# Tensor-engine order in the decoder layer's trip: the transposes of the quantised cross-attention input relative to the cross-attention output turn and the cross value projection

A Trainium2 kernel in raw Bass, reviewed for correctness before it was run.

## The reference

~~~python
import numpy as np
import jax
import jax.numpy as jnp
def _softmax(x, axis=-1):
    return jax.nn.softmax(x, axis=axis)
def _gelu(x):
    return jax.nn.gelu(x, approximate=True)
def _silu(x):
    return jax.nn.silu(x)
def _sigmoid(x):
    return jax.nn.sigmoid(x)
def _layernorm(x, axis=-1, eps=1e-05):
    m = jnp.mean(x, axis=axis, keepdims=True)
    v = jnp.var(x, axis=axis, keepdims=True)
    return (x - m) / jnp.sqrt(v + eps)
def _scatter_add(tgt, idx, src, axis=0):
    return tgt.at[idx].add(src)
def _segment_sum(src, seg, n):
    return jax.ops.segment_sum(src, seg, n)
kernel_name = 'mk_decoder_preln_d1_seqx_r4_5abea3'
def setup_inputs(seed: int=0):
    np.random.seed(seed)
    _w = jnp.asarray
    def _rec_inputs():
        import jax
        import jax.numpy as jnp
        _rk = jax.random.key(seed)
        x = -0.0003929 + 0.9999 * jax.random.normal(jax.random.fold_in(_rk, 1), (32, 128, 512), jnp.float32)
        _lenS = 128 - jax.random.randint(jax.random.fold_in(_rk, 7), (32,), 0, max(1, 128 // 4) + 1, jnp.int32)
        _lenS2 = 128 - jax.random.randint(jax.random.fold_in(_rk, 8), (32,), 0, max(1, 128 // 4) + 1, jnp.int32)
        _ctx_2048P = jax.random.normal(jax.random.fold_in(_rk, 11), (32, 16, 512), jnp.float32)
        _ctx_2048c = jax.random.dirichlet(jax.random.fold_in(_rk, 511), 0.3 * jnp.ones((16,), jnp.float32), (32, 128))
        _ctx_2048t = jnp.einsum('bsk,bkd->bsd', _ctx_2048c, _ctx_2048P)
        _ctx_2048t = _ctx_2048t * jax.lax.rsqrt(jnp.mean(jnp.square(_ctx_2048t)) + 1e-12) * 0.953939
        ctx_2048 = -0.000514642 + 1.00011 * (_ctx_2048t + 0.3 * jax.random.normal(jax.random.fold_in(_rk, 611), (32, 128, 512), jnp.float32))
        return (x, ctx_2048)
    x, ctx_2048 = _rec_inputs()
    def _L0_attn_setup():
        import jax, jax.numpy as jnp
        import numpy as np
        B, T, E, H = (2, 512, 512, 16)
        D = E // H
        ROPE_BASE = 10000.0
        def _rope(x):
            t, d = (x.shape[-2], x.shape[-1])
            j = jnp.arange(d // 2, dtype=x.dtype)
            thetas = ROPE_BASE ** (-2.0 * j / d)
            m = jnp.arange(1, t + 1, dtype=x.dtype)
            ang = m[:, None] * thetas[None, :]
            C = jnp.concatenate([ang, ang], axis=-1)
            x_rot = jnp.concatenate([-x[..., d // 2:], x[..., :d // 2]], axis=-1)
            return x * jnp.cos(C) + x_rot * jnp.sin(C)
        key = jax.random.key(seed)
        ks = jax.random.split(key, 9)
        s = 1.0 / np.sqrt(E)
        return {'x': jax.random.normal(ks[0], (B, T, E), jnp.float32), 'Wq': jax.random.normal(ks[1], (E, E), jnp.float32) * s, 'bq': jax.random.normal(ks[2], (E,), jnp.float32) * s, 'Wk': jax.random.normal(ks[3], (E, E), jnp.float32) * s, 'bk': jax.random.normal(ks[4], (E,), jnp.float32) * s, 'Wv': jax.random.normal(ks[5], (E, E), jnp.float32) * s, 'bv': jax.random.normal(ks[6], (E,), jnp.float32) * s, 'Wo': jax.random.normal(ks[7], (E, E), jnp.float32) * s, 'bo': jax.random.normal(ks[8], (E,), jnp.float32) * s}
    _L0_attn_all = _L0_attn_setup()
    _L0_attn_in = {k: v for k, v in _L0_attn_all.items() if k in ('Wq', 'bq', 'Wk', 'bk', 'Wv', 'bv', 'Wo', 'bo')}
    del _L0_attn_all
    def _L0_xattn_setup():
        import jax, jax.numpy as jnp
        import numpy as np
        NUM_HEADS = 16
        def _qdq(x):
            s = jnp.maximum(jnp.max(jnp.abs(x), axis=-1, keepdims=True) / 127.0, 1e-08)
            return jnp.clip(jnp.round(x / s), -127.0, 127.0) * s
        key = jax.random.key(seed)
        ks = jax.random.split(key, 8)
        B, N, M, D = (2, 1024, 128, 512)
        w_std = 0.02
        return {'x': jax.random.normal(ks[0], (B, N, D), jnp.float32), 'cond': jax.random.normal(ks[1], (B, M, D), jnp.float32), 'wq': jax.random.normal(ks[2], (D, D), jnp.float32) * w_std, 'bq': jax.random.normal(ks[3], (D,), jnp.float32) * w_std, 'wkv': jax.random.normal(ks[4], (2 * D, D), jnp.float32) * w_std, 'bkv': jax.random.normal(ks[5], (2 * D,), jnp.float32) * w_std, 'wp': jax.random.normal(ks[6], (D, D), jnp.float32) * w_std, 'bp': jax.random.normal(ks[7], (D,), jnp.float32) * w_std}
    _L0_xattn_all = _L0_xattn_setup()
    _L0_xattn_in = {k: v for k, v in _L0_xattn_all.items() if k in ('wq', 'bq', 'wkv', 'bkv', 'wp', 'bp')}
    del _L0_xattn_all
    def _L0_ffn_setup():
        import jax, jax.numpy as jnp
        import numpy as np
        B, S, H = (2, 256, 512)
        E, K, F = (64, 8, 192)
        CAP = 128
        key = jax.random.key(seed)
        k1, k2, k3, k4, k5 = jax.random.split(key, 5)
        scale_h = 1.0 / np.sqrt(H)
        scale_f = 1.0 / np.sqrt(F)
        return {'hidden_states': jax.random.normal(k1, (B, S, H), jnp.float32), 'router_w': jax.random.normal(k2, (E, H), jnp.float32) * scale_h, 'w_gate': jax.random.normal(k3, (E, H, F), jnp.float32) * scale_h, 'w_up': jax.random.normal(k4, (E, H, F), jnp.float32) * scale_h, 'w_down': jax.random.normal(k5, (E, F, H), jnp.float32) * scale_f}
    _L0_ffn_all = _L0_ffn_setup()
    _L0_ffn_in = {k: v for k, v in _L0_ffn_all.items() if k in ('router_w', 'w_gate', 'w_up', 'w_down')}
    del _L0_ffn_all
    return {'x': x, 'ctx_2048': ctx_2048, 'L0_attn_Wq': _L0_attn_in['Wq'], 'L0_attn_bq': _L0_attn_in['bq'], 'L0_attn_Wk': _L0_attn_in['Wk'], 'L0_attn_bk': _L0_attn_in['bk'], 'L0_attn_Wv': _L0_attn_in['Wv'], 'L0_attn_bv': _L0_attn_in['bv'], 'L0_attn_Wo': _L0_attn_in['Wo'], 'L0_attn_bo': _L0_attn_in['bo'], 'L0_xattn_wq': _L0_xattn_in['wq'], 'L0_xattn_bq': _L0_xattn_in['bq'], 'L0_xattn_wkv': _L0_xattn_in['wkv'], 'L0_xattn_bkv': _L0_xattn_in['bkv'], 'L0_xattn_wp': _L0_xattn_in['wp'], 'L0_xattn_bp': _L0_xattn_in['bp'], 'L0_ffn_router_w': _L0_ffn_in['router_w'], 'L0_ffn_w_gate': _L0_ffn_in['w_gate'], 'L0_ffn_w_up': _L0_ffn_in['w_up'], 'L0_ffn_w_down': _L0_ffn_in['w_down']}
def reference(x, ctx_2048, L0_attn_Wq, L0_attn_bq, L0_attn_Wk, L0_attn_bk, L0_attn_Wv, L0_attn_bv, L0_attn_Wo, L0_attn_bo, L0_xattn_wq, L0_xattn_bq, L0_xattn_wkv, L0_xattn_bkv, L0_xattn_wp, L0_xattn_bp, L0_ffn_router_w, L0_ffn_w_gate, L0_ffn_w_up, L0_ffn_w_down):
    import jax
    import jax.numpy as jnp
    def _L0_attn_ref(x, Wq, bq, Wk, bk, Wv, bv, Wo, bo):
        import jax, jax.numpy as jnp
        import numpy as np
        B, T, E, H = (2, 512, 512, 16)
        D = E // H
        ROPE_BASE = 10000.0
        def _rope(x):
            t, d = (x.shape[-2], x.shape[-1])
            j = jnp.arange(d // 2, dtype=x.dtype)
            thetas = ROPE_BASE ** (-2.0 * j / d)
            m = jnp.arange(1, t + 1, dtype=x.dtype)
            ang = m[:, None] * thetas[None, :]
            C = jnp.concatenate([ang, ang], axis=-1)
            x_rot = jnp.concatenate([-x[..., d // 2:], x[..., :d // 2]], axis=-1)
            return x * jnp.cos(C) + x_rot * jnp.sin(C)
        b, t, e = x.shape
        def proj(W, bias):
            y = jnp.einsum('bte,fe->btf', x, W) + bias
            return y.reshape(b, t, H, D).transpose(0, 2, 1, 3)
        q = _rope(proj(Wq, bq))
        k = _rope(proj(Wk, bk))
        v = proj(Wv, bv)
        scale = jnp.sqrt(jnp.asarray(D, x.dtype))
        att = jnp.einsum('bhqd,bhkd->bhqk', q, k) / scale
        causal = jnp.tril(jnp.ones((t, t), bool))
        att = jnp.where(causal, att, -jnp.inf)
        att = jax.nn.softmax(att, axis=-1)
        y = jnp.einsum('bhqk,bhkd->bhqd', att, v)
        y = y.transpose(0, 2, 1, 3).reshape(b, t, e)
        y = jnp.einsum('bte,fe->btf', y, Wo) + bo
        return y
    def _L0_xattn_ref(x, cond, wq, bq, wkv, bkv, wp, bp):
        import jax, jax.numpy as jnp
        import numpy as np
        NUM_HEADS = 16
        def _qdq(x):
            s = jnp.maximum(jnp.max(jnp.abs(x), axis=-1, keepdims=True) / 127.0, 1e-08)
            return jnp.clip(jnp.round(x / s), -127.0, 127.0) * s
        B, N, C = x.shape
        M = cond.shape[1]
        H = NUM_HEADS
        Dh = C // H
        q = _qdq(x) @ _qdq(wq).T + bq
        kv = cond @ wkv.T + bkv
        k, v = jnp.split(kv, 2, axis=-1)
        q = q.reshape(B, N, H, Dh)
        k = k.reshape(B, M, H, Dh)
        v = v.reshape(B, M, H, Dh)
        scale = 1.0 / np.sqrt(Dh)
        attn = jax.nn.softmax(jnp.einsum('bnhd,bmhd->bhnm', q, k) * scale, axis=-1)
        o = jnp.einsum('bhnm,bmhd->bnhd', attn, v).reshape(B, N, C)
        out = _qdq(o) @ _qdq(wp).T + bp
        return out
    def _L0_ffn_ref(hidden_states, router_w, w_gate, w_up, w_down):
        import jax, jax.numpy as jnp
        import numpy as np
        B, S, H = (2, 256, 512)
        E, K, F = (64, 8, 192)
        CAP = 128
        b, s, h = hidden_states.shape
        T = b * s
        xf = hidden_states.reshape(T, h)
        logits = xf @ router_w.T
        scores = jax.nn.softmax(logits.astype(jnp.float32), axis=-1)
        topk_w, topk_idx = jax.lax.top_k(scores, K)
        topk_w = topk_w / (topk_w.sum(axis=-1, keepdims=True) + 1e-20)
        slot_expert = topk_idx.reshape(-1)
        slot_token = jnp.repeat(jnp.arange(T), K)
        onehot = jax.nn.one_hot(slot_expert, E, dtype=jnp.int32)
        pos = (jnp.cumsum(onehot, axis=0) * onehot).sum(-1) - 1
        valid = pos < CAP
        dest = jnp.where(valid, slot_expert * CAP + pos, E * CAP)
        buf = jnp.zeros((E * CAP + 1, h), xf.dtype).at[dest].set(xf[slot_token])
        xb = buf[:E * CAP].reshape(E, CAP, h)
        gate = jnp.einsum('ech,ehf->ecf', xb, w_gate)
        up = jnp.einsum('ech,ehf->ecf', xb, w_up)
        hmid = jax.nn.silu(gate) * up
        yb = jnp.einsum('ecf,efh->ech', hmid, w_down).reshape(E * CAP, h)
        yb = jnp.concatenate([yb, jnp.zeros((1, h), yb.dtype)], axis=0)
        slot_out = yb[dest] * topk_w.reshape(-1)[:, None].astype(yb.dtype)
        out = jnp.zeros((T, h), yb.dtype).at[slot_token].add(slot_out)
        return out.reshape(b, s, h)
    x = x + _L0_attn_ref(_layernorm(x, axis=-1), L0_attn_Wq, L0_attn_bq, L0_attn_Wk, L0_attn_bk, L0_attn_Wv, L0_attn_bv, L0_attn_Wo, L0_attn_bo)
    x = x + _L0_xattn_ref(_layernorm(x, axis=-1), ctx_2048, L0_xattn_wq, L0_xattn_bq, L0_xattn_wkv, L0_xattn_bkv, L0_xattn_wp, L0_xattn_bp)
    x = x + _L0_ffn_ref(_layernorm(x, axis=-1), L0_ffn_router_w, L0_ffn_w_gate, L0_ffn_w_up, L0_ffn_w_down)
    return x
_drawn_inputs = setup_inputs
def setup_inputs(seed=0):
    import zlib
    import numpy as np
    out = dict(_drawn_inputs(seed))
    spreads = {}
    factors = {'L0_attn_bq': 3.982,
     'L0_attn_bk': 6.271,
     'L0_xattn_wq': 4.79,
     'L0_xattn_bq': 64.0,
     'L0_xattn_bkv': 3.452}
    for name, (base, spread) in spreads.items():
        noise = np.random.default_rng([zlib.crc32(name.encode()), seed]).standard_normal(out[name].shape)
        drawn = base * np.exp(spread * noise) if base else spread * noise
        out[name] = jnp.asarray(drawn.astype(out[name].dtype))
    for name, factor in factors.items():
        out[name] = (out[name] * factor).astype(out[name].dtype)
    return out
~~~

## The kernel before

This version passed the check below.

Parts that the change does not touch are left out, as marked.

~~~python
from contextlib import ExitStack
import numpy as np
import concourse.bass as bass
from concourse import mybir
F32 = mybir.dt.float32
F32R = mybir.dt.float32r
BF16 = mybir.dt.bfloat16
U32 = mybir.dt.uint32
ALU = mybir.AluOpType
ACT = mybir.ActivationFunctionType
AX_X = mybir.AxisListType.X
P = 128
B = 32
D = 512
KT = D // P
H = 16
DH = D // H
NG = 4
GH = H // NG
E = 64
TOPK = 8
CAP = 128
F = 192
FT = F - P
HALF = D // 2
ROW = D + 2 * E
TOKENS = B * P
SLOTS = E * CAP
NOWHERE = 2 * SLOTS
SCALE = float(DH) ** -0.5
LN_EPS = 1e-5
ROUND = 1.5 * 2.0 ** 23
QMAX = 127.0
MASKED = -1e30
N_INIT = 7
RING = 16
NROWS = 8
# ... lines 38 to 54 left out
def layer(nc, x, ctxT_in, qT_w, kT_w, vT_w, oT_w, xkT_w, xvT_w, xq_w, xp_w, biases, vb, xkb, xvb, ob, xbq, xbp, routerT,
          w_gate, w_up, w_down, cos_t, sin_t, ident_f, causal, prior, slot0, out):
    routed = nc.dram_tensor("routed", (SLOTS, ROW), F32).ap()
    st = ExitStack()
    def sb(name, shape, dt=F32):
        return st.enter_context(nc.sbuf_tensor(name, shape, dt))
    def sem(name):
        return st.enter_context(nc.semaphore(name))
    with st:
        bank = st.enter_context(nc.psum_tensor("bank", [P, 8, 512], F32))
# ... lines 65 to 111 left out
        W = {}
        with ExitStack() as attention_only:
            def early(name, shape, dt=F32):
                return attention_only.enter_context(nc.sbuf_tensor(name, shape, dt))
# ... lines 116 to 150 left out
        SMALL_AT = [0]
# ... lines 152 to 206 left out
        STAGE = [probs, probsT] + [t[:, :].rearrange("p (g n) -> p g n", g=KT) for t in (wide_a, wide_b)]
        N_CONST = 12
# ... lines 209 to 379 left out
        def _(pe):
# ... lines 381 to 414 left out
                        own = slice(j * DH, (j + 1) * DH)
                        last = pe.matmul(bank[:, b, i * P:(i + 1) * P], q[own, i, :], keys[own, i, :],
                                         start=not masked, stop=not masked or i == NG - 1)
                        if i == NG - 1:
                            last.then_inc(done, 1)
            def turn_probs(b, g, done):
                for j in range(GH):
                    last = pe.transpose(bank[:, b, j * P:(j + 1) * P], probs[:, g, j * P:(j + 1) * P], idf[:, :])
                last.then_inc(done, 1)
            def weigh_turned(b, g, values, done):
                for i in range(NG):
                    h = i * GH + g
                    last = pe.matmul(bank[i * DH:(i + 1) * DH, b, g * P:(g + 1) * P], values[:, h * DH:(h + 1) * DH],
                                     probsT[:, g, i * P:(i + 1) * P], start=True, stop=True)
                last.then_inc(done, 1)
            def router_logits(b):
                for t in range(KT):
                    last = pe.matmul(bank[:, b, 0:E], x3T[:, t * P:(t + 1) * P], router_w[:, t, :],
                                     start=(t == 0), stop=(t == KT - 1))
                last.then_inc(p_log, 1)
            def count_positions(b):
                pe.matmul(bank[:, b, E:2 * E], before[:, :], chosen[:, :], start=True, stop=False)
                pe.matmul(bank[:, b, E:2 * E], ones_b[:, :], chosen_before[:, :], start=False,
                          stop=True).then_inc(p_pos, 1)
            def turn_keys(m):
                if isinstance(m, int):
                    reached(pe, d_rope, m, 5, 5)
                reached(pe, a_xpT, m - 2, 4, 1)
                turn(4, roped[:, D:2 * D], p_kT)
            def positions(m):
                reached(pe, d_r1, m, 11, 10)
                count_positions(6)
            def weigh_cross_1(m):
                reached(pe, a_xpT, m, 4, 3)
                weigh_turned(5, 1, xv_sb, p_xpv)
            def turn_queries(m):
                if isinstance(m, int):
                    reached(pe, d_x1, m - 1, 1, 1)
                reached(pe, a_xpT, m - 2, 4, 4)
                turn(2, roped[:, 0:D], p_qT)
            def turn_x(m):
                if isinstance(m, int):
                    reached(pe, d_ln["self"], m, 7, 7)
                turn(1, xn, p_xT)
            def weigh_cross_3(m):
                weigh_turned(5, 3, xv_sb, p_xpv)
            def weigh_cross_0(m):
                if isinstance(m, int):
                    reached(pe, a_xpT, m, 4, 4)
                weigh_turned(5, 0, xv_sb, p_xpv)
            def weigh_cross_2(m):
                weigh_turned(5, 2, xv_sb, p_xpv)
            def turn_cross_keys(m):
                reached(pe, e_xk, m, 1, 1)
                turn(0, xk_sb, p_xkT)
            def self_scores(m):
                reached(pe, e_qT, m, 1, 1)
                reached(pe, d_r2, m - 3, 6, 6)
                scores((2, 6, 3, 7), qT, kT, True, p_s)
            def turn_cross_attention(m):
                reached(pe, e_oT, m, 1, 1)
                turn(4, xatt, p_xo)
            def cross_values_b(m):
                reached(pe, e_xkT, m, 1, 1)
                project(0, cT_hi, cT_lo, "xv", 1, True, False).then_inc(p_xv, 1)
            def turn_quantised_x(m):
                reached(pe, d_q8, m, 5, 5)
                turn_bf16(5, xq8, p_q8T)
            def cross_values_c(m):
                project(0, cT_hi, cT_lo, "xv", 2, False, False).then_inc(p_xv, 1)
            def cross_values_a(m):
                project(0, cT_hi, cT_lo, "xv", 0, False, True).then_inc(p_xv, 1)
            def queries_a(m):
                reached(pe, a_xT, m, 1, 1)
                reached(pe, d_xatt, m - 3, 2, 2)
                project(4, xT_hi, xT_lo, "q", 0, True, False).then_inc(p_q, 1)
            def keys_a(m):
                reached(pe, a_q8T, m - 2, 1, 1)
                project(5, xT_hi, xT_lo, "k", 0, True, False).then_inc(p_k, 1)
            def turn_probs_1(m):
                reached(pe, d_norm, m, 8, 2)
                reached(pe, a_exp, m, 4, 2)
                turn_probs(3, 1, p_pT)
            def cross_queries(m):
                if isinstance(m, int):
                    reached(pe, a_q8T, m, 1, 1)
                project_int8(1, xq8T, xq_wT, p_cq)
            def queries_b(m):
                project(4, xT_hi, xT_lo, "q", 1, False, False).then_inc(p_q, 1)
            def turn_quantised_o(m):
                reached(pe, d_o8, m, 5, 5)
                reached(pe, a_exp, m + 2, 4, 3)
                turn_bf16(2, xo8, p_o8T)
            def keys_b(m):
                project(5, xT_hi, xT_lo, "k", 1, False, False).then_inc(p_k, 1)
            def turn_cross_queries(m):
                reached(pe, a_cq, m, 1, 1)
                turn(1, cq, p_cqT)
            def cross_output(m):
                reached(pe, a_o8T, m, 1, 1)
                reached(pe, e_xv, m + 1, 1, 1)
                project_int8(0, xo8T, xp_wT, p_xp)
            def turn_probs_2(m):
                reached(pe, d_norm, m, 8, 4)
                turn_probs(6, 2, p_pT)
            def turn_probs_0(m):
                if isinstance(m, int):
                    reached(pe, a_pT, m, 4, 1)
                reached(pe, d_norm, m, 8, 6)
                turn_probs(3, 0, p_pT)
            def queries_c(m):
                if isinstance(m, int):
                    reached(pe, d_xT, m, 1, 1)
                project(4, xT_hi, xT_lo, "q", 2, False, True).then_inc(p_q, 1)
            def cross_scores(m):
                reached(pe, e_cqT, m, 1, 1)
                reached(pe, d_x2, m - 1, 2, 2)
                scores((2, 0, 7, 1), cqT, xkT, False, p_xs)
            def turn_probs_3(m):
                reached(pe, d_norm, m, 8, 8)
                reached(pe, a_pT, m, 4, 2)
                turn_probs(6, 3, p_pT)
            def weigh_1(m):
                reached(pe, a_pT, m, 4, 3)
                weigh_turned(3, 1, v_sb, p_pv)
            def keys_c(m):
                project(5, xT_hi, xT_lo, "k", 2, False, True).then_inc(p_k, 1)
            def weigh_3(m):
                reached(pe, a_pT, m, 4, 4)
                weigh_turned(3, 3, v_sb, p_pv)
            def weigh_2(m):
                weigh_turned(3, 2, v_sb, p_pv)
            def weigh_0(m):
                weigh_turned(3, 0, v_sb, p_pv)
            def values_a(m):
                project(6, xT_hi, xT_lo, "v", 0, True, False).then_inc(p_v, 1)
            def values_b(m):
                project(6, xT_hi, xT_lo, "v", 1, False, False).then_inc(p_v, 1)
            def output_b(m):
                reached(pe, a_aT, m, 1, 1)
                project(2, attT_hi, attT_lo, "o", 1, True, False).then_inc(p_o, 1)
            def values_c(m):
                project(6, xT_hi, xT_lo, "v", 2, False, True).then_inc(p_v, 1)
            def output_a(m):
                project(2, attT_hi, attT_lo, "o", 0, False, False).then_inc(p_o, 1)
            def turn_normed(m):
                reached(pe, d_aT, m + 2, 1, 1)
                reached(pe, a_normed, m, 1, 1)
                turn(3, row_of(m)[:, 0:D], p_x3T)
            def output_c(m):
                if isinstance(m, int):
                    reached(pe, d_aT, m, 1, 1)
                project(2, attT_hi, attT_lo, "o", 2, False, True).then_inc(p_o, 1)
            def turn_cross_probs_1(m):
                if isinstance(m, int):
                    reached(pe, a_xexp, m, 4, 2)
                turn_probs(0, 1, p_xpT)
            def logits(m):
                reached(pe, a_x3T, m, 1, 1)
                router_logits(3)
            def turn_cross_probs_2(m):
                reached(pe, d_rope, m + 2, 5, 5)
                if isinstance(m, int):
                    reached(pe, a_xexp, m, 4, 3)
                turn_probs(4, 2, p_xpT)
            def cross_keys_a(m):
                reached(pe, g_cT, m, 2, 1)
                project(7, cT_hi, cT_lo, "xk", 0, True, False).then_inc(p_xk, 1)
            def turn_cross_probs_0(m):
                reached(pe, d_x1, m + 1, 1, 1)
                turn_probs(2, 0, p_xpT)
            def turn_cross_probs_3(m):
                reached(pe, a_xexp, m, 4, 4)
                turn_probs(5, 3, p_xpT)
            def cross_keys_c(m):
                reached(pe, g_cT, m, 2, 2)
                project(7, cT_hi, cT_lo, "xk", 2, False, False).then_inc(p_xk, 1)
            def cross_keys_b(m):
                project(7, cT_hi, cT_lo, "xk", 1, False, True).then_inc(p_xk, 1)
            def body(cur):
                if has(cur - 2):
                    turn_keys(cur - 2)
                if has(cur - 5):
                    positions(cur - 5)
                if has(cur - 2):
                    turn_queries(cur - 2)
                if has(cur - 1):
                    turn_x(cur - 1)
                if has(cur - 4):
                    weigh_cross_1(cur - 4)
                if has(cur - 4):
                    weigh_cross_3(cur - 4)
                if has(cur - 4):
                    weigh_cross_0(cur - 4)
                if has(cur - 4):
                    weigh_cross_2(cur - 4)
                if has(cur - 3):
                    turn_cross_keys(cur - 3)
                if has(cur - 2):
                    self_scores(cur - 2)
                if has(cur - 4):
                    turn_cross_attention(cur - 4)
                if has(cur - 3):
                    cross_values_b(cur - 3)
                if has(cur - 3):
                    turn_quantised_x(cur - 3)
                if has(cur - 3):
                    cross_values_c(cur - 3)
                if has(cur - 3):
                    cross_values_a(cur - 3)
                if has(cur - 1):
                    queries_a(cur - 1)
                if has(cur - 1):
                    keys_a(cur - 1)
                if has(cur - 2):
                    turn_probs_1(cur - 2)
                if has(cur - 3):
                    cross_queries(cur - 3)
                if has(cur - 1):
                    queries_b(cur - 1)
                if has(cur - 4):
                    turn_quantised_o(cur - 4)
                if has(cur - 1):
                    keys_b(cur - 1)
                if has(cur - 3):
                    turn_cross_queries(cur - 3)
                if has(cur - 4):
                    cross_output(cur - 4)
                if has(cur - 2):
                    turn_probs_2(cur - 2)
                if has(cur - 2):
                    turn_probs_0(cur - 2)
                if has(cur - 1):
                    queries_c(cur - 1)
                if has(cur - 3):
                    cross_scores(cur - 3)
                if has(cur - 2):
                    turn_probs_3(cur - 2)
                if has(cur - 1):
                    keys_c(cur - 1)
                if has(cur - 2):
                    weigh_1(cur - 2)
                if has(cur - 2):
                    weigh_3(cur - 2)
                if has(cur - 2):
                    weigh_2(cur - 2)
                if has(cur - 2):
                    weigh_0(cur - 2)
                if has(cur - 1):
                    values_a(cur - 1)
                if has(cur - 1):
                    values_b(cur - 1)
                if has(cur - 2):
                    output_b(cur - 2)
                if has(cur - 1):
                    values_c(cur - 1)
                if has(cur - 2):
                    output_a(cur - 2)
                if has(cur - 4):
                    turn_normed(cur - 4)
                if has(cur - 2):
                    output_c(cur - 2)
                if has(cur - 3):
                    turn_cross_probs_1(cur - 3)
                if has(cur - 4):
                    logits(cur - 4)
                if has(cur - 3):
                    turn_cross_probs_2(cur - 3)
                if has(cur - 2):
                    cross_keys_a(cur - 2)
                if has(cur - 3):
                    turn_cross_probs_0(cur - 3)
                if has(cur - 3):
                    turn_cross_probs_3(cur - 3)
                if has(cur - 2):
                    cross_keys_c(cur - 2)
                if has(cur - 2):
                    cross_keys_b(cur - 2)
            def turn_quantised_weights():
                pe.wait_ge(s_lo_dve, len(weights_in))
                pe.wait_ge(s_vspread, 1)
                project(7, attT_hi, attT_lo, "o", 0, True, False)
                project(7, attT_hi, attT_lo, "o", 1, False, False)
                project(7, attT_hi, attT_lo, "o", 2, False, True).then_inc(s_wT, 1)
                for n, staged in enumerate((roped[:, :], packed[:, :])):
                    pe.wait_ge(s_wprep, n + 1)
                    if n == 1:
                        pe.wait_ge(s_wTr, 1)
                    src = staged.bitcast(BF16).rearrange("p (g n) -> p g n", g=KT)
                    for t in range(KT):
                        for g in range(KT):
                            last = pe.transpose(bank_bf16(t)[:, g * P:(g + 1) * P],
                                                src[:, g, t * P:(t + 1) * P], idb[:, :])
                    last.then_inc(s_wT, 1)
                pe.wait_ge(s_wprep, 3)
                pe.wait_ge(s_att, 1)
                for g in range(KT):
                    last = pe.matmul(bank[:, 7, g * P:(g + 1) * P], ones_f, xn2[:, g * P:(g + 1) * P],
                                     start=True, stop=True)
                last.then_inc(s_wT, 1)
            pe.wait_ge(s_ident, 16)
            body(1)
            pe.wait_ge(s_lo_dve, 3)
            pe.wait_ge(s_init, N_INIT)
            body(2)
            turn_quantised_weights()
            pe.wait_ge(s_const, 16 * N_CONST)
            pe.wait_ge(s_wTr, 3)
            for cur in range(3, 7):
                body(cur)
            with pe.Fori(7, B + 1) as cur:
                body(cur)
            for cur in range(B + 1, B + 6):
                body(cur)
            def turn_rows(n, k, use):
                until(pe, s_rows[k % NROWS], use * 32)
                until(pe, m_xTc, n - 2)
                for t in range(KT):
                    last = pe.transpose(bank[:, k % 2, t * P:(t + 1) * P], rows[k % NROWS][:, t:D:KT], idf[:, :])
                last.then_inc(m_xT, 1)
            def gate_up(n, k, use):
                until(pe, m_xTc, n)
                until(pe, s_ring[k], use * 96)
                until(pe, m_h, n - 2)
                for t in range(KT):
                    last = pe.matmul(bank[:, 2 + k % 2, 0:2 * F], rowsT[k % 2][:, t * P:(t + 1) * P],
                                     w_gu[k][:, :, t, :], start=(t == 0), stop=(t == KT - 1))
                last.then_inc(m_gu, 1)
            def down(n, k):
                until(pe, m_hTc, n)
                until(pe, m_dlo, n)
                until(pe, m_y, nth(n - 2, 2, 2))
                parts = ((hiddenT_hi, dn_hi), (hiddenT_hi, dn_lo), (hiddenT_lo, dn_hi))
                for c in range(2):
                    cols = slice(c * HALF, (c + 1) * HALF)
                    for part, (lhsT, rhs) in enumerate(parts):
                        pe.matmul(bank[:, half_bank(c, k), cols], lhsT[k % 2][:, 0:P], rhs[k % 2][0][:, cols],
                                  start=(part == 0), stop=False)
                for c in range(2):
                    own, cols = slice(c * FT, (c + 1) * FT), slice(c * HALF, (c + 1) * HALF)
                    for part, (lhsT, rhs) in enumerate(parts):
                        last = pe.matmul(bank[:, half_bank(c, k), cols], lhsT[k % 2][own, P:2 * P],
                                         rhs[k % 2][1][own, :], start=False, stop=(part == 2))
                last.then_inc(m_down, 1)
            def turn_hidden(n, k):
                until(pe, m_h, n)
                until(pe, m_hTc, n - 2)
                for u in range(2):
                    last = pe.transpose(bank[:, 4 + k % 2, u * P:(u + 1) * P], hidden[k % 2][:, u * P:(u + 1) * P],
                                        idf[:, :])
                last.then_inc(m_hT, 1)
            def step(n, k, j):
                if not isinstance(n, int) or n >= 3:
                    gate_up(n - 2, (k - 2) % RING, j + 1 if k >= 2 else j)
                if not isinstance(n, int) or n >= 4:
                    down(n - 3, (k - 3) % RING)
                turn_rows(n, k, j * (RING // NROWS) + (k // NROWS + 1))
                if not isinstance(n, int) or n >= 3:
                    turn_hidden(n - 2, (k - 2) % RING)
            for k in range(RING):
                step(k + 1, k, 0)
            with pe.Fori(1, E // RING) as j:
                for k in range(RING):
                    step(j * RING + (k + 1), k, j)
            for n in (E - 1, E):
                gate_up(n, (n - 1) % RING, E // RING)
                down(n - 1, (n - 2) % RING)
                turn_hidden(n, (n - 1) % RING)
            down(E, RING - 1)
        @block.scalar
        def _(act):
            def copy(dst, src, done):
                act.activation(dst, src, ACT.Copy).then_inc(done, 1)
            def exponentials(b, g, done, negated, total=None):
                for j in range(GH):
                    h = g * GH + j
                    last = act.activation(probs[:, g, j * P:(j + 1) * P], bank[:, b, j * P:(j + 1) * P], ACT.Exp,
                                          bias=negated[:, h:h + 1],
                                          **({"accum_out": total[:, h:h + 1]} if total is not None else {}))
                last.then_inc(done, 1)
            def cross_exp_1(m):
                reached(act, d_xmax, m, 4, 2)
                exponentials(0, 1, a_xexp, xnegmax, xsums)
            def ffn_normed(m):
                reached(act, d_ln["ffn"], m, 7, 7)
                if not spare(m):
                    reached(act, s_scatter, rows_free(m), 128, 128)
                act.activation(row_of(m)[:, 0:D], x2[:, :], ACT.Identity, scale=ln["ffn"]["r"], bias=ffn_shift).then_inc(a_normed, 1)
            def cross_exp_2(m):
                reached(act, d_xmax, m, 4, 3)
                exponentials(7, 2, a_xexp, xnegmax, xsums)
            def copy_normed(m):
                reached(act, p_x3T, m, 1, 1)
                copy(x3T[:, :], bank[:, 3, :], a_x3T)
            def cross_exp_3(m):
                if isinstance(m, int):
                    reached(act, d_xmax, m, 4, 4)
                exponentials(1, 3, a_xexp, xnegmax, xsums)
            def copy_values(m):
                if isinstance(m, int):
                    reached(act, p_v, m, 3, 3)
                copy(v_sb[:, :], bank[:, 6, :], e_v)
            def router_exp(m):
                reached(act, d_r1, m, 11, 1)
                act.activation(router[:, 0, :], bank[:, 3, 0:E], ACT.Exp, bias=l_max, accum_out=e_sum).then_inc(a_rexp, 1)
            def copy_cross_probs_2(m):
# ... lines 821 to 1524 left out
def tables():
# ... lines 1526 to 1529 left out
    return {
# ... lines 1531 to 1536 left out
        "slot0": np.tile(np.float32(NOWHERE) - CAP * np.arange(E, dtype=np.float32), (P, 1)).astype(np.float32),
    }
def kernel(**inputs):
# ... lines 1540 to 1557 left out
    args = {k: nc.dram_tensor(f"in_{k}", v.shape, mybir.dt.from_np(v.dtype), kind="ExternalInput").ap()
            for k, v in arrays.items()}
    out = nc.dram_tensor("out", (B + 1, P, D), F32, kind="ExternalOutput").ap()
# ... lines 1561 to 1564 left out
~~~

## The change

The layer is a software pipeline in which one trip of `body(cur)` works on several tiles of 128 tokens at different stages. The change lets the tensor engine issue `turn_quantised_x(cur - 3)` right after the self-attention scores, ahead of `turn_cross_attention(cur - 4)` and `cross_values_b(cur - 3)`. The quantised rows then reach the cross-query path sooner, and the engine has transposes to run while the turned cross attention is being copied out. Every stage keeps its own semaphore waits and its bank.

~~~diff
--- before.py
+++ after.py
@@ -611,14 +611,14 @@
                 if has(cur - 3):
                     turn_cross_keys(cur - 3)
                 if has(cur - 2):
                     self_scores(cur - 2)
+                if has(cur - 3):
+                    turn_quantised_x(cur - 3)
                 if has(cur - 4):
                     turn_cross_attention(cur - 4)
                 if has(cur - 3):
                     cross_values_b(cur - 3)
-                if has(cur - 3):
-                    turn_quantised_x(cur - 3)
                 if has(cur - 3):
                     cross_values_c(cur - 3)
                 if has(cur - 3):
                     cross_values_a(cur - 3)
~~~

## The check

The check is the build for the chip, then a run in the instruction-level simulator with its race detector on. The run must end, and the outputs must be finite and agree with the reference within bounds. The ways it can end:

A. it passes
B. a data race: two accesses to the same memory (SBUF, PSUM or DRAM) that nothing orders, a PSUM bank conflict among them
C. a semaphore race: a wait that different increments can meet, or an increment or clear that is not ordered with a wait and can change what the wait sees
D. deadlock or hang: instructions wait on each other for ever, whether the build finds the cycle, the simulator stops, or the run times out
E. NaN or inf turns up in an output or on the way
F. wrong values: finite, but they differ from the reference by more than the check allows
G. a read of memory that was never written or still holds another tile's data, or an access out of bounds
H. the build refuses the kernel: no space, an operand or instruction that the hardware rules do not allow, or a check of the builder such as low-precision accumulation
I. the chip stops the program with an error

## The review, before the run

The arithmetic and the increment counts do not change. `p_q8T`, `p_xo` and `p_xv` get the same increments per tile. Only the order of three tensor-engine blocks differs, so the questions are which waits used to stand in front of the moved block, and whether its own wait can still be met.

**Bank 5, in trip order**
- `weigh_cross_1/3/0/2(cur - 4)` write it through `weigh_turned(5, …)`, giving the turned cross attention.
- A copy then takes it to `xatt` and counts `e_oT`. This is inferred: `turn_cross_attention` waits `reached(pe, e_oT, m, 1, 1)` and then turns `xatt` into bank 4.
- `turn_quantised_x(cur - 3)` overwrites bank 5 with `turn_bf16(5, xq8, p_q8T)`.
- `keys_a(cur - 1)` writes it after `reached(pe, a_q8T, m - 2, 1, 1)`, which is tile cur-3.
- `turn_cross_probs_3(cur - 3)` writes it behind the `d_rope` wait in `turn_cross_probs_2`.

The second-to-third step is the doubtful one. The moved block waits only on `reached(pe, d_q8, m, 5, 5)`, which says `xq8` of tile cur-3 is ready. It says nothing direct about bank 5.

Before the change, the release of bank 5 came from `turn_cross_attention`'s `e_oT` wait for tile cur-4, earlier in the same queue. That wait now comes after the overwrite.

**Concrete case: cur = 5, the first trip with both stages**
- The engine writes tile 1's cross attention into bank 5, then runs `turn_cross_keys(2)` and `self_scores(3)`.
- It then transposes `xq8` of tile 2 into bank 5 once `d_q8` has five counts for tile 2.
- None of the waits between (`e_xk` of tile 2, `e_qT` of tile 3 and, in later trips, `d_r2`) names the copy of tile 1 out of bank 5.
- The same pairing holds in each `Fori` trip.

**Can `d_q8` imply the copy?** It can if the `e_oT` copy runs on the Vector engine ahead of tile cur-3's fifth quantisation step, or if that step waits on something later than the copy. The producer of `e_oT` is not shown. The visible `e_` producer, `copy_values` with `e_v`, is on the Scalar engine. Quantisation follows the cross layer norm of x1 and needs nothing from tile cur-4's cross attention. With the copy on the Scalar engine, a PSUM read and a tensor-engine write of the same bank and partitions are unordered. The Trainium skill's "PSUM — Partial Sum Buffer" lists such a pair as a collision that the hardware does not arbitrate.

**Deadlock**
- The new order needs `d_q8(cur - 3)` before `p_xo(cur - 4)`.
- If the Vector engine did `d_xatt(cur - 4)` ahead of that quantisation, the two would wait on each other.
- `queries_a` still waits unconditionally on `d_xatt` of tile cur-4 after the `d_q8` wait, while many implied waits are limited to `isinstance(m, int)`. That suggests `d_xatt` follows `d_q8`.
- `p_xv` cannot close a cycle through a wait for a tile's third count: its last two increments were already after the moved block.

**Found safe**
- Bank 4: `turn_keys` precedes `self_scores`, whose `e_qT` wait is unmoved, and `queries_a` keeps its `d_xatt` wait.
- Bank 0: `cross_values_b` keeps `e_xkT` and still precedes parts c and a, so `start` and `stop` stay in order.
- Bank 5 afterwards: `keys_a` still waits on `a_q8T`.
- Bank 5 in the first trips, before any cross attention exists: `turn_keys` waits on `d_rope`.
- `xq8`: the `d_q8` wait moved with the block.
- Shapes, dtypes, space and numerics are untouched.

The least trusted place is `turn_quantised_x`, which writes bank 5 without a wait on `e_oT`. A detector should report the pair even if timing happened to keep the values right.

Chances: A 26%, B 59%, C 1%, D 8%, E 1%, F 3%, G 1%, H 0.5%, I 0.5%.

Forecast: B.

## The result

The version failed with a data race.

~~~text
PsumBankConflict: PSUM bank conflict (core 0): PE WRITE(bank) and the earlier Activation READ(bank) both use PSUM bank 5, partitions 0-31, and nothing orders them: the earlier instruction is Activation instruction #102 and engine PE is only synchronized with Activation instructions through #101. Two engines may not access one 2048-byte PSUM bank within the same 32-partition quadrant at the same time, reads included and whether or not their bytes overlap (here partitions 0-127 on Activation and 0-127 on PE): the bank is one single-ported RAM per partition and the hardware does not arbitrate. On trn2 the NEFF runs to completion and NRT reports TRAINIUM_NC_ERROR_TYPE_PSUM_COLLISION (NRT_EXEC_COMPLETED_WITH_ERR, code 1004), a colliding read can return corrupted data and a colliding Activation or DVE write is mostly dropped; measured for every pairing of a PE write, an Activation read or write and a DVE read or write in one block, clean across quadrants and across banks. Order the two with a semaphore wait, or put them on different banks. (neuron-cc's scheduler fences such pairs, in a pass concourse does not run; Tile serializes the accesses to each PSUM bank.)
Prior Instruction I-4282 : ACT Activation wait:S[pe_xpv]>=4 out=[dt.float32@xatt_set:[[512, 128], [1, 512]]] in=[dt.float32@bank_set+2560:[[4096, 128], [1, 512]], 0, 1, 0] func=ActivationFunctionType.Copy  update:S[turned_cross_attention_copied]++1
Current Instruction I-1457 :  PE Matmult wait:S[dve_quant_x]>=10 out=[dt.bfloat16@bank_set+5120:[[8192, 128], [1, 128]]] in=[dt.bfloat16@idb_set:[[128, 128], [1, 128]], dt.bfloat16@xq8_set:[[512, 128], [1, 128]]] start_tensor_calc=True stop_tensor_calc=True is_transpose=True tile_size=(128, 128) tile_position=(0, 0) 
~~~

## The repair

A later version passed the same check. Against the failing version:

~~~diff
--- before.py
+++ after.py
@@ -473,18 +473,19 @@
                 scores((2, 6, 3, 7), qT, kT, True, p_s)
             def turn_cross_attention(m):
                 reached(pe, e_oT, m, 1, 1)
                 turn(4, xatt, p_xo)
             def cross_values_b(m):
                 reached(pe, e_xkT, m, 1, 1)
                 project(0, cT_hi, cT_lo, "xv", 1, True, False).then_inc(p_xv, 1)
             def turn_quantised_x(m):
                 reached(pe, d_q8, m, 5, 5)
+                reached(pe, e_oT, m - 1, 1, 1)
                 turn_bf16(5, xq8, p_q8T)
             def cross_values_c(m):
                 project(0, cT_hi, cT_lo, "xv", 2, False, False).then_inc(p_xv, 1)
             def cross_values_a(m):
                 project(0, cT_hi, cT_lo, "xv", 0, False, True).then_inc(p_xv, 1)
             def queries_a(m):
                 reached(pe, a_xT, m, 1, 1)
                 reached(pe, d_xatt, m - 3, 2, 2)
                 project(4, xT_hi, xT_lo, "q", 0, True, False).then_inc(p_q, 1)
~~~

## Why

**The fault.** `turn_quantised_x(cur - 3)` overwrites PSUM bank 5 with `turn_bf16(5, xq8, p_q8T)`. Its only wait is `reached(pe, d_q8, m, 5, 5)`, which says that `xq8` is ready and does not say that bank 5 has been read out.

The bank's previous content in the same trip is the turned cross attention of tile cur-4. The four `weigh_cross_*` blocks write it through `weigh_turned(5, …)`, each counting `p_xpv` once. The scalar engine copies it out.

In the old order, `turn_cross_attention(cur - 4)` stood earlier in the tensor queue. Its `reached(pe, e_oT, m, 1, 1)` was there for reading `xatt`, but it also released bank 5 for the block behind it. The change put the overwrite in front of that wait.

**The message.**
- The earlier access is an Activation `Copy` into `xatt_set`. It reads `bank_set+2560` in fp32, which is byte 10240, or 5 × 2048: bank 5.
- It waits `S[pe_xpv]>=4`, the four counts of the first tile. It raises `turned_cross_attention_copied`, which fits the semaphore that the code calls `e_oT`.
- The later access is the transpose of `xq8_set` to `bank_set+5120` in bf16, again byte 10240.
- It waits `S[dve_quant_x]>=10`. At five counts per tile that is the second tile's fifth.

So the pair is tile n's copy against tile n+1's transposes, which are stages cur-4 and cur-3 of one trip.

After the `weigh_cross_*` blocks the tensor engine's printed waits are on `e_xk`, `e_qT`, `d_r2` and `d_q8`. Together with everything before them, these order it only through Activation instruction #101. The copy is #102, so it may still be reading bank 5 when the transposes start.

**The repair.** The one added line, `reached(pe, e_oT, m - 1, 1, 1)`, removes the fault. With m = cur-3, m-1 is cur-4, exactly the tile whose copy must have finished. The copy instruction itself carries the increment, so the wait is a true completion order and cures the race.

The wait cannot close a cycle through the copy's shown wait. The copy waits for four `p_xpv` counts, and the `weigh_cross_*` blocks that raise them stand earlier in the tensor queue. The repaired version ran to the end and passed.

The new order of the blocks stays. `turn_cross_attention` keeps its own `e_oT` wait. The two are equal in trips that run both stages, but the last tile's `turn_cross_attention` falls in a trip with no `turn_quantised_x`, so that wait is still needed.

The price is that the moved transposes can no longer run while the copy is in progress. Whether the reorder still gains time is not run. Moving the block back would also restore the order, since the version before the change passed.

**Not settled.** The evidence does not show which wait gave the order through #101. It does not show whether the outputs would have been wrong, because the check stopped at the race. The run reports one trip only. The same pairing in later trips follows from the code and is not shown by the run.

## On a chip

Yes, it could do harm on a chip. The Trainium skill's "PSUM — Partial Sum Buffer" measured a tensor-engine write overlapping a scalar-engine read of one bank and quadrant: the hardware does not arbitrate, the run ends with status 1004, and the read mostly gets wrong data. Whether the two overlap in a given run depends on timing, which nothing shown measures.

## The review in hindsight

The forecast was right, and so was the place: "`turn_quantised_x`, which writes bank 5 without a wait on `e_oT`". The deciding step was to list bank 5's users in trip order and ask which line released the bank before the move. That led to "the release of bank 5 came from `turn_cross_attention`'s `e_oT` wait", a wait that belongs to another block.

The review then named every printed wait left between the `weigh_cross_*` blocks and the overwrite and found none for the copy. It said openly that the producer of `e_oT` is not shown, and pointed to the scalar engine only through `copy_values`, the visible `e_` producer. The message confirms the scalar engine, and its counts, `pe_xpv` 4 and `dve_quant_x` 10, match the review's pairing of the first tile with the second.

One supporting step, that quantisation "needs nothing from tile cur-4's cross attention", holds for the data by the reference. Whether some wait in the Vector engine's stream still put it behind the copy could not be read, because that stream is not printed. The run bore out the conclusion drawn from it.

## What to carry to other kernels

When a block moves earlier in an engine's queue, list the waits it moves past and ask what each one released, not only what its own block needed it for. A wait that guards an SBUF read can also be the only release of the PSUM bank that the copy drained. For each PSUM bank, write down its users in trip order and name the wait between each read and the next write. A wait that the new data is ready does not by itself say that the old data has left the bank.
